# A change to a kernel

A Trainium2 kernel in raw Bass. Each change is traced through the code before it is run; then its result is given, and at the end why.

## The inputs

From the reference program:

~~~python
kernel_name = 'mk_adaln_d1_jaxref_r8_2598e1'
~~~

The reference program's inputs, by name, type and shape:

~~~text
L0_attn_x: float32 [16, 256, 256]
L0_attn_w0: float32 [2, 128, 128]
L0_attn_w1: float32 [2, 128, 128]
L0_attn_w2: float32 [2, 128, 128]
L0_attn_W_qkv: float32 [256, 768]
L0_attn_W_lr: float32 [256, 6]
L0_attn_b_lr: float32 [6]
L0_attn_W_proj: float32 [256, 256]
L0_attn_onorm_w: float32 [128]
L0_ffn_gate_w: float32 [64, 256]
L0_ffn_w_gate: float32 [64, 176, 256]
L0_ffn_w_up: float32 [64, 176, 256]
L0_ffn_w_down: float32 [64, 256, 176]
L0_ffn_sh_gate: float32 [352, 256]
L0_ffn_sh_up: float32 [352, 256]
L0_ffn_sh_down: float32 [256, 352]
L0_c: float32 [16, 256]
L0_wmod: float32 [256, 1536]
~~~

## The kernel

This version passes the check below. Parts that the changes do not touch are left out, as marked.

~~~python
from contextlib import ExitStack
import numpy as np
import concourse.bass as bass
from concourse import mybir
F32 = mybir.dt.float32
BF16 = mybir.dt.bfloat16
I32 = mybir.dt.int32
ACT = mybir.ActivationFunctionType
ALU = mybir.AluOpType
AX_X = mybir.AxisListType.X
P = 128
B, L, D = 16, 256, 256
H, HD = 2, 128
KD = D // P
N = B * L
UPB = L // P
NLR = 3 * H
CH = 64
NC = L // CH
BG = 4
NG = B // BG
E, TOPK = 64, 6
# ... lines 23 to 45 left out
class Sig:
    def __init__(self, sems, name, per, step=1, ahead=False):
        self.sem = sems.take(name)
        self.per, self.step, self.off = per, step, per if ahead else 0
    def prefill(self, eng):
        eng.sem_inc(self.sem, self.off * self.step)
    def at(self, it, j):
        return (it * self.per + (self.off + j)) * self.step
    def before(self, it, j):
        return (it * self.per + (self.off - self.per + j)) * self.step
def pipelined(eng, its, order, stages):
    deep = max(lag for _, lag in order)
    def body(it):
        for s, lag in order:
            item = it - lag
            if s in stages and (not isinstance(item, int) or 0 <= item < its):
                stages[s](item)
    for it in range(deep):
        body(it)
    with eng.Fori(deep, its) as it:
        body(it)
    for it in range(its, its + deep):
        body(it)
def make_identity(nc, pool, ident, done, value=1.0):
    pool.memset(ident, 0.0).then_inc(done, 1)
    pool.wait_ge(done, 1)
    pool.affine_select(out=ident, in_=ident, compare_op=ALU.not_equal, fill=value, base=0,
                       pattern=[[-1, P]], channel_multiplier=1).then_inc(done, 1)
def phase_modulation(nc, T):
    with ExitStack() as ctx:
        sems = ctx.enter_context(PhaseSems(nc))
        def sb(name, shape, dt=F32):
            return ctx.enter_context(nc.sbuf_tensor("m_" + name, shape, dt))
        def sem(name):
            return sems.take(name)
        ct = sb("ct", [P, KD * B])
        ec = sb("ec", [P, KD * B])
        wm = sb("wm", [P, KD, 6 * D])
        mod = sb("mod", [B, 6, D])
        mag = sb("mag", [B, 2, D])
        sgn = sb("sgn", [B, 2, D])
        psM = ctx.enter_context(nc.psum_tensor("psM", [P, 3, 512], F32))
        loaded, exp_done, dve_done, mm_done, stored = (sem(n) for n in (
            "mod_loaded", "mod_exp", "mod_dve", "mod_mm", "mod_stored"))
        block = ctx.enter_context(nc.Block())
        @block.sync
        def _(sp):
            sp.dma_start(ct[:, :].rearrange("p (k b) -> p k b", k=KD),
                         T["cT"].rearrange("(k p) b -> p k b", p=P)).then_inc(loaded, 16)
            sp.dma_start(wm[:, :, :], T["wmod"].rearrange("(k p) n -> p k n", p=P)).then_inc(loaded, 16)
            sp.wait_ge(dve_done, 12)
            sp.dma_start(T["mod"].rearrange("b j d -> b (j d)"), mod[:, :, :].rearrange("b j d -> b (j d)")).then_inc(stored, 16)
            sp.wait_ge(stored, 16)
        @block.scalar
        def _(act):
            act.wait_ge(loaded, 32)
            act.activation(ec[:, :], ct[:, :], ACT.Exp, scale=-1.0).then_inc(exp_done, 1)
        @block.tensor
        def _(pe):
            pe.wait_ge(dve_done, 3)
            for n in range(3):
                for k in range(KD):
                    mm = pe.matmul(psM[0:B, n, :], ct[:, k * B:(k + 1) * B], wm[:, k, n * 512:(n + 1) * 512],
                                   start=(k == 0), stop=(k == KD - 1))
            mm.then_inc(mm_done, 1)
        @block.vector
        def _(v):
            n = [0]
            def step(ins):
                ins.then_inc(dve_done, 1)
                n[0] += 1
                v.wait_ge(dve_done, n[0])
            v.wait_ge(exp_done, 1)
            step(v.tensor_scalar(ec[:, :], ec[:, :], 1.0, None, ALU.add))
            step(v.reciprocal(ec[:, :], ec[:, :]))
            step(v.tensor_tensor(ct[:, :], ct[:, :], ec[:, :], ALU.mult))
            v.wait_ge(mm_done, 1)
            step(v.tensor_copy(mod[:, :, :].rearrange("b j d -> b (j d)"),
                               psM[0:B, :, :].rearrange("b n d -> b (n d)")))
            scales, gates = mod[:, 1:6:3, :], mod[:, 2:6:3, :]
            step(v.tensor_scalar(scales, scales, 1.0, None, ALU.add))
            step(v.tensor_scalar(mag[:, :, :], gates, -1.0, None, ALU.mult))
            step(v.tensor_tensor(mag[:, :, :], mag[:, :, :], gates, ALU.max))
            step(v.tensor_scalar(mag[:, :, :], mag[:, :, :], 0.25, None, ALU.max))
            step(v.tensor_scalar(sgn[:, :, :], gates, 0.0, None, ALU.is_ge))
            step(v.tensor_scalar(sgn[:, :, :], sgn[:, :, :], 2.0, -1.0, ALU.mult, ALU.add))
# ... lines 132 to 139 stand in the diff
            return ctx.enter_context(nc.sbuf_tensor("q_" + name, shape, dt))
        def ps(name, shape, dt=F32):
            return ctx.enter_context(nc.psum_tensor("q_" + name, shape, dt))
        def sig(name, per, step=1, ahead=False):
            return Sig(sems, "q_" + name, per, step, ahead)
        ident = sb("ident", [P, P])
        wqkv = sb("wqkv", [P, KD, 3 * D])
        wlr = sb("wlr", [P, KD, NLR])
        blr = sb("blr", [P, NLR])
        x = sb("x", [P, UPB, D])
        scale1 = sb("scale1", [P, D])
        shift = sb("shift", [P, D])
        stats = sb("stats", [P, UPB, 6])
        aggr = sb("aggr", [P, UPB, 2])
        rstd = sb("rstd", [P, UPB])
        xn = sb("xn", [P, UPB, D])
        hm = sb("hm", [P, UPB, D])
        hT = sb("hT", [P, UPB, KD, P])
        ex = sb("ex", [P, UPB, 3 * D])
        y = sb("y", [P, UPB, 3 * D])
        sq = sb("sq", [P, UPB, 2 * D])
        ssum = sb("ssum", [P, UPB, 4])
        nrm = sb("nrm", [P, UPB, 4])
        zl = sb("zl", [P, UPB, NLR])
        tT = sb("tT", [P, UPB, 3 * H, P])
        half = sb("half", [P, UPB, 4])
        mhalf = sb("mhalf", [P, UPB])
        psH = ps("psH", [P, UPB, KD, P])
        psQ = ps("psQ", [P, UPB, 1024])
        psT = ps("psT", [P, 1024])
        wload = sems.take("q_wload")
        id_done = sems.take("q_ident")
        consts = sems.take("q_consts")
        carrier = sems.take("q_carrier")
        x_in = sig("x_in", 3, 16)
        st = sig("stats", 2)
        ag = sig("aggr", 2)
        lv = sig("lnv", 1)
        rs = sig("rstd", 1)
        xnd = sig("xn", 2)
        h1 = sig("h1", 1)
        hd = sig("h", 1)
        hps = sig("hps", 1, ahead=True)
        hTd = sig("hT", 1, ahead=True)
        qps = sig("qps", 2, ahead=True)
        exd = sig("ex", 2)
        yd = sig("y", 2, ahead=True)
        zd = sig("z", 2, ahead=True)
        sqd = sig("sq", 2)
        ssd = sig("ss", 2, ahead=True)
        nrd = sig("nrm", 1)
        n1 = sig("n1", 1)
        n2 = sig("n2", 1)
# ... lines 193 to 200 stand in the diff
        def _(sp):
            def load(b):
                sp.dma_start(x[:, :, :], xv[bass.ds(b, 1), :, :, :].rearrange("b p u d -> (b p) u d")).then_inc(x_in.sem, 16)
                for j, dst in ((1, scale1), (0, shift)):
                    src = T["mod"][bass.ds(b, 1), j, :].broadcast_to([P, D])
                    sp.dma_start(dst[:, :], src).then_inc(x_in.sem, 16)
            load(0)
# ... lines 208 to 214 stand in the diff
                sp.wait_ge(hd.sem, hd.at(it, 1))
# ... lines 216 to 236 stand in the diff
            pool.memset(half[:, :, :], 0.5).then_inc(consts, 1)
            pool.memset(mhalf[:, :], -0.5).then_inc(consts, 1)
            pool.wait_ge(consts, 2)
            def stats_root(it):
                pool.wait_ge(lv.sem, lv.at(it, 1))
                pool.tensor_tensor(rstd[:, :], rstd[:, :], mhalf[:, 0:UPB], ALU.pow).then_inc(rs.sem, 1)
            def modulate(it):
                pool.wait_ge(xnd.sem, xnd.at(it, 2))
                pool.wait_ge(x_in.sem, x_in.at(it, 3))
                pool.tensor_tensor(xn[:, :, :], xn[:, :, :], scale1[:, :].unsqueeze(1).broadcast_to([P, UPB, D]),
                                   ALU.mult).then_inc(h1.sem, 1)
                pool.wait_ge(h1.sem, h1.at(it, 1))
                pool.wait_ge(hps.sem, hps.before(it, 1))
                pool.tensor_tensor(hm[:, :, :], xn[:, :, :], shift[:, :].unsqueeze(1).broadcast_to([P, UPB, D]),
                                   ALU.add).then_inc(hd.sem, 1)
            def norm_root(it):
                pool.wait_ge(ssd.sem, ssd.at(it, 2))
                pool.tensor_tensor(nrm[:, :, :], ssum[:, :, :], half[:, :, :], ALU.pow).then_inc(nrd.sem, 1)
            pipelined(pool, B, ORDER, {STATS: stats_root, MODULATE: modulate, NORM: norm_root})
        @block.tensor
        def _(pe):
            hps.prefill(pe)
            qps.prefill(pe)
            tps.prefill(pe)
            pe.wait_ge(id_done, 2)
            pe.wait_ge(wload, 48)
            def turn_h(it):
                pe.wait_ge(hd.sem, hd.at(it, 1))
                pe.wait_ge(hTd.sem, hTd.before(it, 1))
                for u in range(UPB):
                    for k in range(KD):
                        mm = pe.transpose(psH[:, u, k, :], hm[:, u, k * P:(k + 1) * P], ident[:, :])
                mm.then_inc(hps.sem, 1)
            def qkv(it):
                pe.wait_ge(hTd.sem, hTd.at(it, 1))
                for u in range(UPB):
                    pe.wait_ge(yd.sem, yd.before(it, u + 1))
                    pe.wait_ge(zd.sem, zd.before(it, u + 1))
                    for lo, hi in ((0, 512), (512, 768)):
                        for k in range(KD):
                            pe.matmul(psQ[:, u, lo:hi], hT[:, u, k, :], wqkv[:, k, lo:hi], start=(k == 0), stop=(k == KD - 1))
                    for k in range(KD):
                        mm = pe.matmul(psQ[:, u, 768:768 + NLR], hT[:, u, k, :], wlr[:, k, :], start=(k == 0), stop=(k == KD - 1))
                    mm.then_inc(qps.sem, 1)
            def turn_y(it):
                for u in range(UPB):
                    pe.wait_ge(qkd.sem, qkd.at(it, u + 1))
                    pe.wait_ge(tTd.sem, tTd.before(it, 2) if u == 0 else tTd.at(it, 1))
                    for j in range(3 * H):
                        mm = pe.transpose(psT[:, j * P:(j + 1) * P], y[:, u, j * P:(j + 1) * P], ident[:, :])
                    mm.then_inc(tps.sem, 1)
            pipelined(pe, B, ORDER, {TURNH: turn_h, QKV: qkv, TURNY: turn_y})
        @block.scalar
        def _(act):
            hTd.prefill(act)
            tTd.prefill(act)
            act.preload_act_table_set(ACT_SET)
            def evict_h(it):
                act.wait_ge(hps.sem, hps.at(it, 1))
                act.wait_ge(qps.sem, qps.before(it, 2))
                act.activation(hT[:, :, :, :].rearrange("p u k t -> p (u k t)"),
                               psH[:, :, :, :].rearrange("p u k t -> p (u k t)"), ACT.Copy).then_inc(hTd.sem, 1)
            def sigmoid(it):
                for u in range(UPB):
                    act.wait_ge(qps.sem, qps.at(it, u + 1))
                    act.wait_ge(yd.sem, yd.before(it, u + 1))
                    act.activation(ex[:, u, :], psQ[:, u, 0:768], ACT.Sigmoid).then_inc(exd.sem, 1)
            def square(it):
                for u in range(UPB):
                    act.wait_ge(yd.sem, yd.at(it, u + 1))
# ... lines 307 to 317 stand in the diff
            zd.prefill(v)
            ssd.prefill(v)
            v.wait_ge(wload, 48)
            def token_stats(it):
                v.wait_ge(x_in.sem, x_in.at(it, 3))
                for u in range(UPB):
                    v.bn_stats(stats[:, u, :], x[:, u, :]).then_inc(st.sem, 1)
                for u in range(UPB):
                    v.wait_ge(st.sem, st.at(it, u + 1))
                    v.sem_inc(carrier, 1)
                    v.bn_aggr(aggr[:, u, :], stats[:, u, :]).then_inc(ag.sem, 1)
                v.wait_ge(ag.sem, ag.at(it, 2))
                v.tensor_scalar(rstd[:, :], aggr[:, :, 1], 1e-5, None, ALU.add).then_inc(lv.sem, 1)
            def normalise(it):
                v.wait_ge(rs.sem, rs.at(it, 1))
                v.wait_ge(hps.sem, hps.before(it, 1))
                for u in range(UPB):
# ... lines 335 to 341 stand in the diff
                                           in1=blr[:, :], op0=ALU.add, op1=ALU.add).then_inc(zd.sem, 1)
                    v.tensor_tensor(y[:, u, :], psQ[:, u, 0:768], ex[:, u, :], ALU.mult).then_inc(yd.sem, 1)
            def sum_squares(it):
                for u in range(UPB):
                    v.wait_ge(sqd.sem, sqd.at(it, u + 1))
                    v.tensor_reduce(ssum[:, u, :], sq[:, u, :].rearrange("p (j d) -> p j d", d=HD),
                                    AX_X, ALU.add).then_inc(ssd.sem, 1)
            def norm_qk(it):
                v.wait_ge(nrd.sem, nrd.at(it, 1))
                v.tensor_scalar(nrm[:, :, :], nrm[:, :, :], 1e-5, None, ALU.add).then_inc(n1.sem, 1)
                v.wait_ge(n1.sem, n1.at(it, 1))
                v.reciprocal(nrm[:, :, :], nrm[:, :, :]).then_inc(n2.sem, 1)
                v.wait_ge(n2.sem, n2.at(it, 1))
                for u in range(UPB):
# ... lines 356 to 362 stand in the diff
        sems = ctx.enter_context(PhaseSems(nc))
        z, a, lr = (ctx.enter_context(nc.sbuf_tensor(n, [P, TT * NLR], F32)) for n in ("rz", "ra", "rl"))
        s_in, s_neg, s_exp, s_ln, s_lr, s_out = (sems.take("r_" + n) for n in (
            "in", "neg", "exp", "ln", "lr", "out"))
        block = ctx.enter_context(nc.Block())
        @block.sync
        def _(sp):
            sp.dma_start(z[:, :], T["zlr"].rearrange("(p t) j -> p (t j)", p=P)).then_inc(s_in, 16)
            sp.wait_ge(s_lr, 1)
            sp.dma_start(T["lr"].rearrange("(p t) j -> p (t j)", p=P), lr[:, :]).then_inc(s_out, 16)
            sp.wait_ge(s_out, 16)
        @block.vector
        def _(v):
            v.wait_ge(s_in, 16)
            v.scalar_tensor_tensor(out=a[:, :], in0=z[:, :], scalar=-1.0, in1=z[:, :],
                                   op0=ALU.mult, op1=ALU.min).then_inc(s_neg, 1)
            v.wait_ge(s_ln, 1)
            v.scalar_tensor_tensor(out=lr[:, :], in0=z[:, :], scalar=0.0, in1=a[:, :],
                                   op0=ALU.max, op1=ALU.add).then_inc(s_lr, 1)
        @block.scalar
        def _(act):
            act.preload_act_table_set("natural_log_exp_and_others")
            act.wait_ge(s_neg, 1)
            act.activation(a[:, :], a[:, :], ACT.Exp).then_inc(s_exp, 1)
            act.wait_ge(s_exp, 1)
            act.activation(a[:, :], a[:, :], ACT.Ln, bias=1.0).then_inc(s_ln, 1)
def phase_fast_weights(nc, T):
    W1, W2, W0 = 0, 1, 2
    BETA = round(NS_B / NS_C * 64) / 64
    ALPHA = BETA * NS_C / NS_B
    LOTS, Q = 3, 4
    M = LOTS * Q
    STAGES = 16
    TOK, GRAD, TURN, GRAM, NORM, POLY, X2S, TURN2, GRAM2, POLY2, LAST, SQUARE, RENORM, BACK, READ, OUT = range(STAGES)
    LAG = 6
    ITS = NG * NC
    with ExitStack() as ctx:
        sems = ctx.enter_context(PhaseSems(nc))
        def sb(name, shape, dt=F32):
            return ctx.enter_context(nc.sbuf_tensor("f_" + name, shape, dt))
        def sig(name, per, step=1, ahead=False):
            return [Sig(sems, f"f_{name}{x}", per, step, ahead) for x in range(2)]
        identb = sb("identb", [P, P], BF16)
        identf = sb("identf", [P, P])
        ones_b = sb("ones_b", [P, 1], BF16)
        ones_f = sb("ones_f", [P, P])
        beta_i = sb("beta_i", [P, P], BF16)
        half = sb("half", [P, M])
        WT = sb("WT", [P, LOTS, 2, Q, P])
        Wn = sb("Wn", [P, LOTS, 2, Q, P])
        wn0 = sb("wn0", [P, M])
        qT = sb("qT", [P, 2, H, 2, CH])
        kvT = sb("kvT", [P, 2, 2 * H, 2, CH])
        kv = sb("kv", [P, 2, 2 * D])
        lr = sb("lr", [P, 2, NLR])
        s, sg, us, hid, dhb, dg1, dg = (sb(n, [P, 2, D]) for n in ("s", "sg", "us", "hid", "dhb", "dg1", "dg"))
        X, XT, sq, A, Bm, X2, X2T, A2, B2, g3 = (sb(n, [P, 2, LOTS, Q, P], BF16) for n in (
            "X", "XT", "sq", "A", "Bm", "X2", "X2T", "A2", "B2", "g3"))
        t3 = sb("t3", [P, 2, LOTS, Q, P])
        wsq = sb("wsq", [P, 2, LOTS, Q, P])
        ssb, nb = (sb(n, [P, 2, M], BF16) for n in ("ssb", "nb"))
        rowsq, r, r2, wss, wnr, wsc = (sb(n, [P, 2, M]) for n in ("rowsq", "r", "r2", "wss", "wnr", "wsc"))
        zs, zg, zT = (sb(n, [P, 2, Q * CH]) for n in ("zs", "zg", "zT"))
        ob = sb("ob", [P, 2, D])
        prod = ctx.enter_context(nc.psum_tensor("prod", [P, 2, LOTS, 512], F32))
        turn = ctx.enter_context(nc.psum_tensor("turn", [P, 2, 2 * 512], BF16))
        consts, preload, initn, firstsq, cleared, carrier = (sems.take("f_" + n) for n in (
            "consts", "preload", "initn", "firstsq", "cleared", "carrier"))
        init = sig("init", 12, 16)
        k_in = sig("k_in", 8, 16)
        q_in = sig("q_in", 2, 16)
        tok = sig("tok", 1)
        sd = sig("s", 1)
        sgd = sig("sg", 1)
        ud = sig("u", 1)
        usd = sig("us", 1)
        dg1d = sig("dg1", 1)
        dgd = sig("dg", 1)
        gfirst = sig("gfirst", 1)
        gps = sig("gps", LOTS, ahead=True)
# ... lines 443 to 449 left out
        x2td = sig("x2t", LOTS, ahead=True)
# ... lines 451 to 456 left out
        gtp = sig("gtp", 1, ahead=True)
# ... lines 458 to 460 left out
        op = sig("op", 1, ahead=True)
        obd = sig("ob", 1, ahead=True)
# ... lines 463 to 465 left out
        kvv = T["kv"].rearrange("(g x s c t) n -> x s g c t n", g=NG, x=2, s=2, c=NC)
# ... lines 467 to 495 left out
        def _(sp):
# ... lines 497 to 500 left out
            def load_weights(x, g):
                sp.wait_ge(op[x].sem, op[x].before(4 * g, 1))
                sp.sem_inc(carrier, 1)
# ... lines 504 to 507 left out
            def load_kv(x, g, c):
                it = g * NC + c
                sp.wait_ge(gps[x].sem, gps[x].before(it, LOTS))
                sp.sem_inc(carrier, 1)
                for j in range(2 * H):
                    sp.dma_start(kvT[:, x, j, :, :], qkvT[x, 2 + j, :, bass.ds(g, 1), :, bass.ds(c, 1), :]
                                 .rearrange("d g s c t -> d (g s c) t")).then_inc(k_in[x].sem, 16)
                for s2 in range(2):
                    rows = slice(CH * s2, CH * s2 + CH)
                    sp.dma_start(kv[rows, x, :], kvv[x, s2, bass.ds(g, 1), bass.ds(c, 1), :, :]
                                 .rearrange("g c t n -> (g c t) n")).then_inc(k_in[x].sem, 16)
                    sp.dma_start(lr[rows, x, :], lrv[x, s2, bass.ds(g, 1), bass.ds(c, 1), :, :]
                                 .rearrange("g c t n -> (g c t) n")).then_inc(k_in[x].sem, 16)
            def load_q(x, g, c):
                sp.wait_ge(gtp[x].sem, gtp[x].before(g * NC + c, 1))
                sp.sem_inc(carrier, 1)
                for j in range(H):
                    sp.dma_start(qT[:, x, j, :, :], qkvT[x, j, :, bass.ds(g, 1), :, bass.ds(c, 1), :]
# ... lines 526 to 537 left out
        def _(pe):
            for sg_ in (gps, gtp, op):
                for x in range(2):
                    sg_[x].prefill(pe)
            pe.wait_ge(consts, 6)
            def tokens(x, it):
                pe.wait_ge(k_in[x].sem, k_in[x].at(it, 8))
                pe.wait_ge(init[x].sem, init[x].at(it // NC, 12))
                pe.wait_ge(obd[x].sem, obd[x].before(it, 1))
# ... lines 547 to 553 left out
            def grads(x, it):
                pe.wait_ge(dgd[x].sem, dgd[x].at(it, 1))
                for b2 in range(2):
                    if b2:
                        pe.wait_ge(gfirst[x].sem, gfirst[x].at(it, 1))
                    for m in range(LOTS):
                        for h in range(H):
                            rows, cols = slice(CH * b2, CH * b2 + CH), slice(h * HD, (h + 1) * HD)
                            kk, vv = kv[rows, x, cols], kv[rows, x, D + h * HD:D + (h + 1) * HD]
# ... lines 563 to 576 left out
            def turn_x(x, it):
                if x:
                    pe.wait_ge(x2td[0].sem, x2td[0].at(it, LOTS))
                else:
                    pe.wait_ge(x2td[1].sem, x2td[1].before(it, LOTS))
# ... lines 582 to 645 left out
        def _(act):
            for x in range(2):
                obd[x].prefill(act)
                x2td[x].prefill(act)
# ... lines 650 to 671 left out
            def square(x, it):
# ... lines 673 to 678 left out
            def output(x, it):
                act.wait_ge(op[x].sem, op[x].at(it, 1))
                act.wait_ge(out[x].sem, out[x].at(it - 1, 2)) if not isinstance(it, int) or it else None
                act.activation(ob[:, x, :], prod[:, x, 2, 0:D], ACT.Copy).then_inc(obd[x].sem, 1)
            both_chains(act, {TOK: sigmoid_gate, GRAD: evict(lambda x, m: X[:, x, m, :, :], gps, xd),
# ... lines 684 to 686 left out
                              LAST: unscale, SQUARE: square, BACK: evict(lambda x, m: Wn[:, m, x, :, :], wnp, wnd),
                              READ: sigmoid_q, OUT: output})
        @block.vector
        def _(v):
# ... lines 691 to 781 left out
            both_chains(v, {TOK: tokens, GRAD: squares, TURN: row_sums, GRAM: totals, NORM: norms,
# ... lines 783 to 785 left out
        def _(pool):
# ... lines 787 to 806 left out
            def store(x, it):
                pool.wait_ge(obd[x].sem, obd[x].at(it, 1))
                pool.sem_inc(carrier, 1)
                for s2 in range(2):
                    if isinstance(it, int):
                        dst = ov[x, s2, it // NC, it % NC, :, :]
                    else:
                        dst = ov[x, s2, bass.ds(it // NC, 1), bass.ds(it % NC, 1), :, :].rearrange("g c t n -> (g c t) n")
# ... lines 815 to 818 left out
def phase_project(nc, T):
    with ExitStack() as ctx:
        sems = ctx.enter_context(PhaseSems(nc))
        def sb(name, shape, dt=F32):
            return ctx.enter_context(nc.sbuf_tensor("p_" + name, shape, dt))
        def ps(name, shape, dt=F32):
            return ctx.enter_context(nc.psum_tensor("p_" + name, shape, dt))
        def sig(name, per, step=1, ahead=False):
            return Sig(sems, "p_" + name, per, step, ahead)
# ... lines 828 to 846 left out
        on = sb("on", [P, UPB, D])
# ... lines 848 to 867 left out
        wload, id_done, consts, scaled, carrier = (sems.take("p_" + n) for n in (
            "wload", "ident", "consts", "scaled", "carrier"))
# ... lines 870 to 875 left out
        otp = sig("otp", 1, ahead=True)
# ... lines 877 to 888 left out
        htd = sig("ht", 1, ahead=True)
        gup = sig("gup", 2, ahead=True)
# ... lines 891 to 893 left out
        hsd = sig("hs", 2, ahead=True)
        hstp = sig("hstp", 2, ahead=True)
        hstd = sig("hst", 2, ahead=True)
        dp = sig("dp", 2)
        shd = sig("sh", 2, ahead=True)
        out = sig("out", 4, 16)
        freed = sig("freed", 1, ahead=True)
        block = ctx.enter_context(nc.Block())
        def rows(name, b):
            return T[name].rearrange("(b u p) n -> b p u n", b=B, p=P)[bass.ds(b, 1), :, :, :].rearrange("b p u n -> (b p) u n")
        @block.sync
        def _(sp):
            def load(b):
                sp.dma_start(x[:, :, :], T["x"].rearrange("b (u p) d -> b p u d", p=P)[bass.ds(b, 1), :, :, :]
                             .rearrange("b p u d -> (b p) u d")).then_inc(in1.sem, 16)
                sp.dma_start(o[:, :, :], rows("o", b)).then_inc(in1.sem, 16)
                for j, dst in ((2, ga), (4, scale1), (3, shift)):
                    sp.dma_start(dst[:, :], T["mod"][bass.ds(b, 1), j, :].broadcast_to([P, D])).then_inc(in1.sem, 16)
# ... lines 912 to 918 left out
            freed.prefill(sp)
            with sp.Fori(0, B) as it:
                sp.wait_ge(hd.sem, hd.at(it, 1))
                sp.sem_inc(carrier, 1)
                load((it + 1) % B)
# ... lines 924 to 926 left out
                sp.sem_inc(carrier, 1)
                sp.dma_start(rows("logits", it), lg[:, :, :]).then_inc(out.sem, 16)
                sp.wait_ge(shd.sem, shd.at(it, 2))
                sp.sem_inc(carrier, 1)
                sp.dma_start(rows("sh", it), sh[:, :, :]).then_inc(out.sem, 16)
                sp.wait_ge(out.sem, out.at(it, 4))
                sp.sem_inc(freed.sem, 1)
            sp.wait_ge(in1.sem, in1.at(B, 5))
        @block.gpsimd
        def _(pool):
# ... lines 937 to 941 left out
            with pool.Fori(0, B) as it:
# ... lines 943 to 947 left out
                pool.wait_ge(freed.sem, freed.before(it, 1))
# ... lines 949 to 960 left out
        def _(pe):
            otp.prefill(pe)
            gup.prefill(pe)
            hstp.prefill(pe)
# ... lines 965 to 967 left out
            with pe.Fori(0, B) as it:
                pe.wait_ge(ond.sem, ond.at(it, 1))
                pe.wait_ge(htd.sem, htd.before(it, 1))
# ... lines 971 to 985 left out
                for u in range(UPB):
                    pe.wait_ge(hsd.sem, hsd.before(it, 2) if u == 0 else hsd.at(it, 1))
# ... lines 988 to 994 left out
                for u in range(UPB):
                    pe.wait_ge(hsd.sem, hsd.at(it, u + 1))
                    pe.wait_ge(hstd.sem, hstd.before(it, 2) if u == 0 else hstd.at(it, 1))
# ... lines 998 to 1002 left out
                    pe.wait_ge(shd.sem, shd.before(it, 2) if u == 0 else shd.at(it, 1))
# ... lines 1004 to 1008 left out
        def _(act):
            htd.prefill(act)
            hstd.prefill(act)
            shd.prefill(act)
            act.preload_act_table_set(ACT_SET)
            with act.Fori(0, B) as it:
# ... lines 1015 to 1018 left out
                act.wait_ge(gup.sem, gup.before(it, 2))
# ... lines 1020 to 1024 left out
                for u in range(UPB):
# ... lines 1026 to 1029 left out
                    if u == 0:
                        act.wait_ge(freed.sem, freed.before(it, 1))
                    act.activation(sh[:, u, :], psD[:, 0:D], ACT.Copy).then_inc(shd.sem, 1)
        @block.vector
        def _(v):
            hsd.prefill(v)
# ... lines 1036 to 1039 left out
            with v.Fori(0, B) as it:
# ... lines 1041 to 1045 left out
                v.wait_ge(otp.sem, otp.before(it, 1))
# ... lines 1047 to 1055 left out
                for u in range(UPB):
                    v.wait_ge(st.sem, st.at(it, u + 1))
                    v.sem_inc(carrier, 1)
# ... lines 1059 to 1063 left out
                for u in range(UPB):
                    v.wait_ge(gup.sem, gup.at(it, u + 1))
                    if u == 0:
                        v.wait_ge(freed.sem, freed.before(it, 1))
# ... lines 1068 to 1071 left out
                    v.wait_ge(hstp.sem, hstp.before(it, u + 1))
                    v.tensor_tensor(hs[:, u, :], psU[:, 0:FS], sgm[:, u, :], ALU.mult).then_inc(hsd.sem, 1)
def phase_route(nc, T, dest, wk, slots, need, freed):
    EP = E + 2
    with ExitStack() as ctx:
        sems = ctx.enter_context(PhaseSems(nc))
        def sb(name, shape, dt=F32):
            return ctx.enter_context(nc.sbuf_tensor("t_" + name, shape, dt))
# ... lines 1080 to 1127 left out
        def _(v):
# ... lines 1129 to 1185 left out
            step(v.memset(freed[:, 0:WRING], TILES_AHEAD))
            step(v.tensor_scalar(freed[:, WRING:E], end[0:1, a, 0:E - WRING], float(TILES_AHEAD), None, ALU.add))
# ... lines 1188 to 1245 left out
        def _(pool):
# ... lines 1247 to 1258 left out
            for t in range(TT):
                for k in range(TOPK):
                    pool.indirect_dma_start(out=T["table"], out_offset=bass.IndirectOffsetOnAxis(dest[:, t, k:k + 1], 0),
                                            in_=tokid[:, t:t + 1], in_offset=None,
                                            bounds_check=NT * P - 1, oob_is_err=False).then_inc(s_scat, 16)
def phase_experts(nc, T, slots, need, freed):
# ... lines 1265 to 1270 left out
    with ExitStack() as ctx:
        sems = ctx.enter_context(PhaseSems(nc))
        def sb(name, shape, dt=F32):
            return ctx.enter_context(nc.sbuf_tensor("e_" + name, shape, dt))
        def ps(name, shape, dt=F32):
            return ctx.enter_context(nc.psum_tensor("e_" + name, shape, dt))
# ... lines 1277 to 1291 left out
        id_done, cleared, carrier, a_carrier, w_in, ready = (sems.take("e_" + n) for n in (
            "ident", "cleared", "carrier", "a_carrier", "w_in", "ready"))
# ... lines 1294 to 1310 left out
        def real(n, lag):
            return not isinstance(n, int) or 0 <= n - lag < NT
        @block.sync
        def _(sp):
            with sp.Fori(0, E) as ex:
                sp.wait_ge(dp, sp.value_load(freed[0:1, bass.ds(ex, 1)], min_val=1, max_val=TILES_AHEAD + NT))
                sp.sem_inc(carrier, 1)
                buf = ex % NB
                for c, key in enumerate(("wgT", "wuT")):
                    sp.dma_start(wgu[:, bass.ds(buf, 1), :, c * F:(c + 1) * F].rearrange("p b k n -> p (b k) n"),
                                 T[key].rearrange("e (k p) n -> e p k n", p=P)
                                 [bass.ds(ex, 1), :, :, :].rearrange("e p k n -> (e p) k n")).then_inc(w_in, 16)
                sp.dma_start(wd[:, bass.ds(buf, 1), 0, :].rearrange("p b n -> p (b n)"),
                             T["wdT"][bass.ds(ex, 1), 0:P, :].rearrange("e p n -> (e p) n")).then_inc(w_in, 16)
                sp.dma_start(wd[0:TAIL, bass.ds(buf, 1), 1, :].rearrange("p b n -> p (b n)"),
                             T["wdT"][bass.ds(ex, 1), P:F, :].rearrange("e p n -> (e p) n")).then_inc(w_in, 16)
                sp.wait_ge(w_in, (ex + 1) * 64)
                sp.sem_inc(ready, 1)
        @block.gpsimd
        def _(pool):
# ... lines 1331 to 1335 left out
            with pool.Fori(0, NI) as it:
                for j in range(TI):
                    n = it * TI + j
                    if j % 4 == 0:
                        pool.wait_ge(xp, thru(n - 5))
                        pool.tensor_tensor(idx[:, j:j + 4], slots[:, bass.ds(n, 4)], zero[:, :], ALU.add).then_inc(idxd, 1)
                        pool.wait_ge(idxd, it * 2 + (j // 4 + 1))
                    pool.wait_ge(xp, thru(n - GB))
                    pool.sem_inc(carrier, 1)
                    pool.indirect_dma_start(out=xg[j % GB][:, :], out_offset=None, in_=T["h2"],
                                            in_offset=bass.IndirectOffsetOnAxis(idx[:, j:j + 1], 0),
                                            bounds_check=N - 1, oob_is_err=False).then_inc(gi[j % GB], 16)
        @block.tensor
        def _(pe):
            for s in (xp, gup, hp, dp):
                pe.sem_inc(s, TILES_AHEAD)
            pe.wait_ge(id_done, 2)
            bufs = {}
            def turn_x(n, j):
                pe.wait_ge(gi[j % GB], (n - j) // TI * 16 + 16 if isinstance(n, int) else (n - j + TI) * (16 // TI))
# ... lines 1356 to 1359 left out
            def expert_of(n):
                return pe.value_load(need[0:1, n:n + 1] if isinstance(n, int) else need[0:1, bass.ds(n, 1)],
                                     min_val=1, max_val=E)
            def gate_up(n, j):
# ... lines 1364 to 1367 left out
                for k in range(KD):
                    mm = pe.matmul(psGU[:, j % 2, 0:2 * F], xT[:, j % 2, k, :],
                                   wgu[:, bass.ds((e1 + (NB - 1)) % NB, 1), k, :].rearrange("p b n -> p (b n)"),
# ... lines 1371 to 1377 left out
            def down(n, j):
# ... lines 1379 to 1381 left out
                buf = bass.ds((e1 + (NB - 1)) % NB, 1)
# ... lines 1383 to 1397 left out
        def _(act):
            for s in (xd, eod):
                act.sem_inc(s, TILES_AHEAD)
            for s in out:
                act.sem_inc(s, 16)
            act.preload_act_table_set(ACT_SET)
            def round_of(n, j):
                return n // OB * 16 if isinstance(n, int) else (n - j % OB) * (16 // OB)
            def step(n, j):
# ... lines 1407 to 1420 left out
                if real(n, 4):
                    m, b = n - 4, (j - 4) % TI
                    act.wait_ge(eod, thru(m))
                    act.sem_inc(a_carrier, 1)
                    dst = eov[m, :, :] if isinstance(m, int) else eov[bass.ds(m, 1), :, :].rearrange("r p n -> (r p) n")
# ... lines 1426 to 1430 left out
        def _(v):
            for s in (sgd, h1, hd, htd):
                v.sem_inc(s, TILES_AHEAD)
# ... lines 1434 to 1448 left out
def phase_combine(nc, T, dest, wk):
    with ExitStack() as ctx:
        sems = ctx.enter_context(PhaseSems(nc))
        def sb(name, shape, dt=F32):
            return ctx.enter_context(nc.sbuf_tensor("c_" + name, shape, dt))
        def sig(name, per, step=1, ahead=False):
            return Sig(sems, "c_" + name, per, step, ahead)
# ... lines 1456 to 1463 left out
        cleared, carrier = (sems.take("c_" + n) for n in ("cleared", "carrier"))
# ... lines 1465 to 1467 left out
        accd = [sig(f"acc{u}", TOPK, ahead=True) for u in range(UPB)]
        m1 = sig("m1", 1)
        yd = sig("y", 1, ahead=True)
        out = sig("out", 1, 16)
        ofree = sig("ofree", 1, ahead=True)
        block = ctx.enter_context(nc.Block())
        def rows(name, b):
            return T[name].rearrange("(b u p) n -> b p u n", b=B, p=P)[bass.ds(b, 1), :, :, :].rearrange("b p u n -> (b p) u n")
        @block.sync
        def _(sp):
            ofree.prefill(sp)
            with sp.Fori(0, B) as it:
                sp.wait_ge(yd.sem, yd.before(it, 1))
                sp.sem_inc(carrier, 1)
                sp.dma_start(x1[:, :, :], rows("x1", it)).then_inc(l_in.sem, 16)
                sp.dma_start(sh[:, :, :], rows("sh", it)).then_inc(l_in.sem, 16)
                sp.dma_start(gb[:, :], T["mod"][bass.ds(it, 1), 5, :].broadcast_to([P, D])).then_inc(l_in.sem, 16)
                sp.wait_ge(yd.sem, yd.at(it, 1))
                sp.sem_inc(carrier, 1)
                sp.dma_start(T["out"].rearrange("b (u p) d -> b p u d", p=P)[bass.ds(it, 1), :, :, :]
                             .rearrange("b p u d -> (b p) u d"), y[:, :, :]).then_inc(out.sem, 16)
                sp.wait_ge(out.sem, out.at(it, 1))
                sp.sem_inc(ofree.sem, 1)
        @block.gpsimd
        def _(pool):
# ... lines 1493 to 1496 left out
            with pool.Fori(0, B) as it:
                for u in range(UPB):
                    pool.wait_ge(accd[u].sem, accd[u].before(it, TOPK))
                    pool.tensor_tensor(idx[:, u, :], dest[:, bass.ds(it * UPB + u, 1), :].rearrange("p a b -> p (a b)"),
                                       zero[:, :], ALU.add).then_inc(idxd.sem, 1)
                    pool.wait_ge(idxd.sem, idxd.at(it, u + 1))
                    pool.sem_inc(carrier, 1)
                    for k in range(TOPK):
                        pool.indirect_dma_start(out=g[u][:, k, :], out_offset=None, in_=T["eo"],
                                                in_offset=bass.IndirectOffsetOnAxis(idx[:, u, k:k + 1], 0),
                                                bounds_check=NT * P - 1, oob_is_err=False).then_inc(gi[u].sem, 16)
        @block.vector
        def _(v):
            for u in range(UPB):
                accd[u].prefill(v)
            yd.prefill(v)
            with v.Fori(0, B) as it:
                v.wait_ge(l_in.sem, l_in.at(it, 3))
                v.wait_ge(yd.sem, yd.before(it, 1))
                for u in range(UPB):
                    v.wait_ge(gi[u].sem, gi[u].at(it, TOPK))
                for k in range(TOPK):
                    for u in range(UPB):
                        w = wk[:, k, bass.ds(it * UPB + u, 1)]
# ... lines 1521 to 1528 left out
                v.wait_ge(ofree.sem, ofree.before(it, 1))
                v.tensor_tensor(y[:, :, :], acc[:, :, :], x1[:, :, :], ALU.add).then_inc(yd.sem, 1)
SCRATCH_KIND = "Internal"
def scratch_shapes():
    return {"mod": (B, 6, D), "kv": (N, 2 * D), "lr": (N, NLR), "zlr": (N, NLR), "qkvT": (3 * H, HD, N),
            "o": (N, D), "x1": (N, D), "h2": (N, D), "sh": (N, D), "logits": (N, E),
            "table": (NT * P, 1), "eo": (NT * P, D)}
def program(nc, T):
# ... lines 1537 to 1541 left out
    with ExitStack() as ctx:
# ... lines 1543 to 1546 left out
        freed = ctx.enter_context(nc.sbuf_tensor("freed", [1, E], I32))
        phase_route(nc, T, dest, wk, slots, need, freed)
        phase_experts(nc, T, slots, need, freed)
# ... lines 1550 to 1557 left out
def kernel(**inputs):
# ... lines 1559 to 1571 left out
    tensors["out"] = nc.dram_tensor("out_0_dram", (B, L, D), F32, kind="ExternalOutput").ap()
# ... lines 1573 to 1575 left out
~~~

## The check

Each version is built for the chip and then run in the instruction-level simulator with its race detector on. The run must end, and the outputs must be finite and agree with the reference within bounds. A version can fail by a data race, a semaphore race, a deadlock, NaN or inf, wrong values, a read of memory that it has not written, or a refusal by the build. The simulator fills memory that was never written with NaN and refuses most reads of bytes that still belong to an earlier tile.

## Change 1, to the kernel above

~~~diff
--- before.py
+++ after.py
@@ -132,8 +132,8 @@
             step(v.tensor_tensor(gates, sgn[:, :, :], mag[:, :, :], ALU.mult))
             v.drain().then_inc(dve_done, 1)
 def phase_qkv(nc, T):
-    STATS, NORMALISE, MODULATE, TURNH, QKV, NORM, TURNY = range(7)
-    ORDER = ((STATS, 0), (QKV, 1), (NORMALISE, 0), (MODULATE, 0), (NORM, 1), (TURNH, 0), (TURNY, 1))
+    STATS, NORMALISE, MODULATE, TURNH, QKV, SILU, NORM, TURNY = range(8)
+    ORDER = ((STATS, 0), (QKV, 1), (NORM, 2), (NORMALISE, 0), (MODULATE, 0), (TURNY, 2), (SILU, 1), (TURNH, 0))
     with ExitStack() as ctx:
         sems = ctx.enter_context(PhaseSems(nc))
         def sb(name, shape, dt=F32):
@@ -193,8 +193,10 @@
         qkd = sig("qk", 2)
         tps = sig("tps", 2, ahead=True)
         tTd = sig("tT", 2, ahead=True)
-        out = sig("out", 6, 16)
-        freed = sig("freed", 1, ahead=True)
+        out_kv = sig("out_kv", 4, 16)
+        out_t = sig("out_t", 2, 16, ahead=True)
+        y_free = sig("y_free", 1, ahead=True)
+        t_free = sig("t_free", 1)
         block = ctx.enter_context(nc.Block())
         xv = T["x"].rearrange("b (u p) d -> b p u d", p=P)
         @block.sync
@@ -208,7 +210,8 @@
             sp.dma_start(wqkv[:, :, :], T["wqkv"].rearrange("(k p) n -> p k n", p=P)).then_inc(wload, 16)
             sp.dma_start(wlr[:, :, :], T["wlr"].rearrange("(k p) n -> p k n", p=P)).then_inc(wload, 16)
             sp.dma_start(blr[:, :], T["blr"].rearrange("(a n) -> a n", a=1).broadcast_to([P, NLR])).then_inc(wload, 16)
-            freed.prefill(sp)
+            y_free.prefill(sp)
+            out_t.prefill(sp)
             def next_load(it):
                 sp.wait_ge(xnd.sem, xnd.at(it, 2))
                 sp.sem_inc(carrier, 1)
@@ -216,21 +219,27 @@
                 sp.sem_inc(carrier, 1)
                 load((it + 1) % B)
             def store(it):
+                sp.wait_ge(out_t.sem, out_t.before(it, 2))
+                sp.sem_inc(t_free.sem, 1)
                 for u in range(UPB):
                     row = it * L + u * P
+                    sp.wait_ge(zd.sem, zd.at(it, u + 1))
+                    sp.sem_inc(carrier, 1)
                     sp.wait_ge(qkd.sem, qkd.at(it, u + 1))
                     sp.sem_inc(carrier, 1)
-                    sp.dma_start(T["kv"][bass.ds(row, P), :], y[:, u, D:3 * D]).then_inc(out.sem, 16)
-                    sp.wait_ge(zd.sem, zd.at(it, u + 1))
-                    sp.dma_start(T["zlr"][bass.ds(row, P), :], zl[:, u, :]).then_inc(out.sem, 16)
+                    sp.dma_start(T["kv"][bass.ds(row, P), :], y[:, u, D:3 * D]).then_inc(out_kv.sem, 16)
+                    sp.dma_start(T["zlr"][bass.ds(row, P), :], zl[:, u, :]).then_inc(out_kv.sem, 16)
+                for u in range(UPB):
+                    row = it * L + u * P
                     sp.wait_ge(tTd.sem, tTd.at(it, u + 1))
                     sp.sem_inc(carrier, 1)
                     sp.dma_start(T["qkvT"][:, :, bass.ds(row, P)].rearrange("j d t -> d j t"),
-                                 tT[:, u, :, :]).then_inc(out.sem, 16)
-                sp.wait_ge(out.sem, out.at(it, 6))
-                sp.sem_inc(freed.sem, 1)
+                                 tT[:, u, :, :]).then_inc(out_t.sem, 16)
+                sp.wait_ge(out_kv.sem, out_kv.at(it, 4))
+                sp.sem_inc(y_free.sem, 1)
             pipelined(sp, B, ORDER, {TURNH: next_load, TURNY: store})
             sp.wait_ge(x_in.sem, x_in.at(B, 3))
+            sp.wait_ge(out_t.sem, out_t.at(B - 1, 2))
         @block.gpsimd
         def _(pool):
             make_identity(nc, pool, ident[:, :], id_done)
@@ -307,11 +316,11 @@
                     act.wait_ge(ssd.sem, ssd.before(it, u + 1))
                     act.activation(sq[:, u, :], y[:, u, 0:2 * D], ACT.Square).then_inc(sqd.sem, 1)
             def evict_y(it):
-                act.wait_ge(freed.sem, freed.before(it, 1))
+                act.wait_ge(t_free.sem, t_free.at(it, 1))
                 for u in range(UPB):
                     act.wait_ge(tps.sem, tps.at(it, u + 1))
                     act.activation(tT[:, u, :, :].rearrange("p j t -> p (j t)"), psT[:, 0:3 * H * P], ACT.Copy).then_inc(tTd.sem, 1)
-            pipelined(act, B, ORDER, {TURNH: evict_h, QKV: sigmoid, NORM: square, TURNY: evict_y})
+            pipelined(act, B, ORDER, {TURNH: evict_h, SILU: sigmoid, NORM: square, TURNY: evict_y})
         @block.vector
         def _(v):
             yd.prefill(v)
@@ -335,7 +344,7 @@
                     v.tensor_scalar(xn[:, u, :], x[:, u, :], aggr[:, u, 0:1], rstd[:, u:u + 1],
                                     ALU.subtract, ALU.mult).then_inc(xnd.sem, 1)
             def silu(it):
-                v.wait_ge(freed.sem, freed.before(it, 1))
+                v.wait_ge(y_free.sem, y_free.before(it, 1))
                 for u in range(UPB):
                     v.wait_ge(exd.sem, exd.at(it, u + 1))
                     v.scalar_tensor_tensor(out=zl[:, u, :], in0=psQ[:, u, 768:768 + NLR], scalar=BASE_LR_INV,
@@ -356,7 +365,7 @@
                     qk = y[:, u, 0:2 * D].rearrange("p (j d) -> p j d", d=HD)
                     v.tensor_tensor(qk, qk, nrm[:, u, :].unsqueeze(2).broadcast_to([P, 4, HD]),
                                     ALU.mult).then_inc(qkd.sem, 1)
-            pipelined(v, B, ORDER, {STATS: token_stats, NORMALISE: normalise, QKV: silu, NORM: sum_squares,
+            pipelined(v, B, ORDER, {STATS: token_stats, NORMALISE: normalise, SILU: silu, NORM: sum_squares,
                                     TURNY: norm_qk})
 def phase_rates(nc, T):
     with ExitStack() as ctx:
~~~

### Trace

1. The diff, hunk by hunk.
 - Stages: `SILU` is split from `QKV`. ORDER becomes STATS 0, QKV 1, NORM 2, NORMALISE 0, MODULATE 0, TURNY 2, SILU 1, TURNH 0, so `deep` is 2.
 - Semaphores: `out` and `freed` become `out_kv` (4 per item, step 16), `out_t` (2, step 16, ahead), `y_free` (ahead) and `t_free` (not ahead).
 - SP prefills `y_free` and `out_t`.
 - `store`: touches `y`, `zl`, `tT` and the DRAM tensors kv, zlr and qkvT, with new waits, and a final wait on `out_t`.
 - ACT: `evict_y` waits on `t_free`, and `sigmoid` moves to SILU.
 - DVE: `silu` waits on `y_free` and moves to SILU.

2. Engine programs for body(it).
 - PE: qkv(it-1), turn_y(it-2), turn_h(it).
 - ACT: square(it-2), evict_y(it-2), sigmoid(it-1), evict_h(it).
 - DVE: token_stats(it), sum_squares(it-2), normalise(it), norm_qk(it-2), silu(it-1).
 - Pool: stats_root(it), norm_root(it-2), modulate(it).
 - SP: store(it-2), next_load(it).
 Bodies 0 and 1 are the prologue, `Fori(2, 16)` the middle, and 16 and 17 the epilogue. Item 15 has silu in body 16 and store in body 17, so every stage runs 16 times.

3. Does any engine wait on something behind itself? Body 0: token_stats(0), stats_root(0), normalise(0) with `hps.before(0,1)` = 1 prefilled, modulate(0), turn_h(0), evict_h(0). Body 1: qkv(0) has hTd(0); `yd.before(0,u+1)` is 1 and 2, covered by the prefill of 2. turn_h(1) needs hd(1), which needs normalise(1) and load(1); that load is issued by next_load(0), whose waits are xnd(0) and hd(0). sigmoid(0) and silu(0) run with `y_free.before(0,1)` = 1 prefilled. Nothing is stuck through body 1.

4. Body 2 and a middle body it. The longest chain starts at square(it-2), which needs yd(it-2) from silu(it-2) in body it-1. Then sum_squares(it-2), norm_root(it-2), normalise(it), norm_qk(it-2), turn_y(it-2), evict_y(it-2), store(it-2), silu(it-1). On Pool, norm_root stands before modulate, and on DVE sum_squares stands before normalise, so Pool's wait on ssd does not need normalise. turn_y follows qkv(it-1), which needs only hTd(it-1) and silu(it-2), both from body it-1. evict_y needs `t_free.at(it-2,1)`, issued at the head of store(it-2) after only `out_t.before(it-2,2)`; that concerns transfers of store(it-3). silu(it-1) needs exd(it-1), and sigmoid(it-1) comes after evict_y, which does not need silu(it-1). Every edge runs forward. The epilogue is the same with stages dropped.

5. Is `y` overwritten while something still reads it? There is one `y`. silu(i+1) waits `y_free.before(i+1,1)` = i+2, meaning the prefill plus i+1 stores. store(i) raises `y_free` only after `out_kv.at(i,4)`, which covers the kv and zlr DMAs. The qkvT DMAs may still run, but they read `tT`. The PE reader is turn_y(i): its last transposes raise tps, evict_y then raises tTd, and `sp.wait_ge(tTd.sem, tTd.at(it, u + 1))` for both u precedes the `y_free` increment. The Trainium skill's TensorE page states that matmuls complete in program order, so the increment on the last transpose covers the six. ACT's square(i) is covered through sqd, then norm_qk and qkd. `zl` is freed by the same out_kv count.

6. Is `tT` overwritten while stores are in flight? evict_y(i) waits `t_free.at(i,1)` = i+1. SP raises it to i+1 only after `out_t.before(i,2)` = (2i+2)·16. For i = 0 that is 32, the prefill; for i = 1 it is 64, prefill plus two whole DMAs; for i = 15 it is 512. Since exactly 2i DMAs have been issued by then, the wait asks for the complete total. The last wait, `out_t.at(15,2)` = (30+2+2)·16 = 544, equals 32 + 32·16. So partial increments of two DMAs cannot be mistaken.

7. `out_kv.at(i,4)` = (4i+4)·16, all issued kv and zlr DMAs; at i = 15 it is 1024. Again the full total, with none of the next item issued. The qkvT DMAs now count on another semaphore, so they cannot fill this one.

8. Does prefilling a DMA semaphore offend a rule? The skill's DMA page says a DMA semaphore "must be 0 at first DMA use". Here `out_t.prefill(sp)` adds 32 from SP, before SP issues any DMA on it, and the value is a multiple of 16. The experts phase prefills `out` with `act.sem_inc(s, 16)` and has a round count in 16s, which suggests the same use, but its DMA lines are left out. The arithmetic is sound; a builder refusal cannot be excluded from the printed lines.

9. kv data: each kv DMA follows `qkd.at(it,u+1)`, so K is normalised; V was written by silu earlier in the same chain. zlr follows zd. The added `zd` wait is carried by `sp.sem_inc(carrier, 1)`. qkvT follows tTd of its own u. Rows are it·256 + u·128; with item it-2 they start at 0.

10. PSUM with sigmoid delayed. `psQ[:, u, :]` is 4 KiB, two banks per u. qkv(it) waits yd and zd of the previous item for its u before writing; sigmoid waits `qps.at`, silu waits exd. PE, ACT and DVE therefore never share a bank at once. psT: turn_y at u = 0 waits `tTd.before(it,2)`, at u = 1 `tTd.at(it,1)`. psH and `hT`: turn_h waits `hTd.before`, and evict_h waits `qps.before(it,2)`, which is qkv(it-1) done.

11. Small buffers under the new order. `ex`: sigmoid(i) waits silu(i-1) through yd. `sq`: square waits `ssd.before`. `ssum`: sum_squares(i) runs after DVE waited nrd(i-1) inside norm_qk(i-1). `nrm`: norm_root(i) waits ssd(i), which follows yd(i), which follows `y_free` of store(i-1), which waited qkd(i-1); so readers of the old `nrm` are complete, not merely issued. `rstd` and `aggr`: token_stats(i) waits x_in(i), loaded after xnd(i-1), hence after normalise(i-1) completed.

12. Names: no printed use of `out` or `freed` in this phase survives the diff; `t_free` is raised only by SP and waited on only by ACT. No tensor is added.

13. Weighing. No fault was met. The riskiest new access is silu(i+1) writing `y` after only the out_kv count; it is closed by SP's two tTd waits before `sp.sem_inc(y_free.sem, 1)`. The residual doubt is the prefilled DMA semaphore. The version is forecast to pass.

Verdict before the run: it passes the check (chance of passing: 90 in 100).

### Result

The version passed the check.

## Why change 1 passed

A near version failed with a data race:

~~~text
RaceCondition: Single-core race (core 0)
WRITE(q_tT) without proper synchronization with prior op READ(q_tT) that updates q_out_t to 432, but this WRITE only waited on q_out_t >= 416. The prior op is SDMA packets on HWDGE queue of SP (qSPDynamicHW) engines 0,1,2,3,4,5,6,7,8,9,10,11,12,13,14,15 (#136 on engine 0).
Prior Instruction I-213 :  SP DMACopy out=[dt.float32@scratch_qkvT_set:R[SP_tmp_211][[4096, 128], [524288, 6], [1, 128]], R64[SP_bcreg1_lo:SP_bcreg1_hi]] in=[dt.float32@q_tT_set:[[1536, 128], [128, 6], [1, 128]], R64[SP_bcreg1_lo:SP_bcreg1_hi]] queue=qSPDynamicHW mode=Copy oob_is_err=True cce_op=AluOpType.bypass single_packet=False ant_dge_precooked=True  update:S[q_out_t]+=16
[cut]
~~~

From that version to this one:

~~~diff
--- before.py
+++ after.py
@@ -195,7 +195,7 @@
         tTd = sig("tT", 2, ahead=True)
         out_kv = sig("out_kv", 4, 16)
-        out_t = sig("out_t", 2, 16)
+        out_t = sig("out_t", 2, 16, ahead=True)
         y_free = sig("y_free", 1, ahead=True)
-        t_free = sig("t_free", 1, ahead=True)
+        t_free = sig("t_free", 1)
         block = ctx.enter_context(nc.Block())
         xv = T["x"].rearrange("b (u p) d -> b p u d", p=P)
@@ -212,5 +212,5 @@
             sp.dma_start(blr[:, :], T["blr"].rearrange("(a n) -> a n", a=1).broadcast_to([P, NLR])).then_inc(wload, 16)
             y_free.prefill(sp)
-            t_free.prefill(sp)
+            out_t.prefill(sp)
             def next_load(it):
                 sp.wait_ge(xnd.sem, xnd.at(it, 2))
@@ -220,7 +220,6 @@
                 load((it + 1) % B)
             def store(it):
-                if not isinstance(it, int) or it > 0:
-                    sp.wait_ge(out_t.sem, out_t.at(it - 1, 2))
-                    sp.sem_inc(t_free.sem, 1)
+                sp.wait_ge(out_t.sem, out_t.before(it, 2))
+                sp.sem_inc(t_free.sem, 1)
                 for u in range(UPB):
                     row = it * L + u * P
@@ -318,5 +317,5 @@
                     act.activation(sq[:, u, :], y[:, u, 0:2 * D], ACT.Square).then_inc(sqd.sem, 1)
             def evict_y(it):
-                act.wait_ge(t_free.sem, t_free.before(it, 1))
+                act.wait_ge(t_free.sem, t_free.at(it, 1))
                 for u in range(UPB):
                     act.wait_ge(tps.sem, tps.at(it, u + 1))
~~~

The fragile place is the single `tT` buffer. ACT may refill it only after both qkvT DMAs of the previous item have landed.

In this version `sp.wait_ge(out_t.sem, out_t.before(it, 2))` asks for 32·it + 32, with 32 prefilled. `sp.sem_inc(t_free.sem, 1)` then runs once per item with no condition, so `t_free.at(it, 1)` = it + 1 is reached only in `store(it)`, after store(it-1)'s DMAs.

The near version guarded the increment with `if not isinstance(it, int) or it > 0:`. Lag is 2 and `Fori` starts at 2, so items 0 to 13 all come from the loop register. Item 0 is therefore not an int, and it waited for 0 and incremented as well. `t_free` was also prefilled with 1, so it ran one ahead: after store(13) it held 1 + 14 = 15, which is what `t_free.before(14, 1)` asks for.

Store(13) had waited for `out_t.at(12, 2)` = 26·16 = 416, the message's figure. Its first qkvT DMA raises the count to 27·16 = 432. The writer's id is cut, so it is likely evict_y(14), which needs 28·16 = 448.

The deciding rule comes from the code: the `isinstance` test is evaluated while building. The message confirms the counts.

The trace in hindsight. The forecast was right. Step 6 decided it: it recounts `out_t` with the prefill (32 for item 0, 512 for item 15, 544 at the end) and one `t_free` increment per item, which is where the near version broke. Recounted, no step fails, though step 9's word "added" is loose: the `zd` wait was already in `store`, and the diff moves it and adds the `sp.sem_inc(carrier, 1)` after it. Step 8 left one doubt open: `out_t.prefill(sp)` adds 32 before the first DMA, while the Trainium skill's DMA rule says the semaphore must be 0 at first DMA use. The result shows that the build and simulator accept the prefill; on a chip it is not run, so that disagreement stands. Step 8's comparison with the experts phase rested on left-out lines, though the forecast did not depend on it.

To carry over. When a first-item exception to a credit semaphore is written as a Python test on the loop index, check whether the first item is built from an int or a loop register, and count prefill plus increments against the waits for that item and the first epilogue item.
